# A change to a kernel

A Trainium2 kernel in Tile for eight cores. Each change is traced through the code before it is run; then its result is given, and at the end why.

## The inputs

The reference program's inputs, by name, type and shape, before any split over the cores:

~~~text
x: bfloat16 [64, 256, 256]
ctx_768: bfloat16 [64, 120, 192]
L0_xattn_Wq: bfloat16 [256, 256]
L0_xattn_Wk: bfloat16 [192, 256]
L0_xattn_Wv: bfloat16 [192, 256]
L0_xattn_Wo: bfloat16 [256, 256]
L0_xattn_bo: bfloat16 [256]
L0_ffn_ln1_g: bfloat16 [256]
L0_ffn_ln1_b: bfloat16 [256]
L0_ffn_w1: bfloat16 [1024, 256]
L0_ffn_b1: bfloat16 [1024]
L0_ffn_ln2_g: bfloat16 [1024]
L0_ffn_ln2_b: bfloat16 [1024]
L0_ffn_w2: bfloat16 [256, 1024]
L0_ffn_b2: bfloat16 [256]
~~~

## The kernel

This version passes the check below.

~~~python
from concourse import mybir
from concourse import bass
from concourse.libnrt import PhysicalAddress, get_dma_mask_from_physical, logical_to_physical_core_id
F32 = mybir.dt.float32
BF = mybir.dt.bfloat16
FH = mybir.dt.float16
ACT = mybir.ActivationFunctionType
OP = mybir.AluOpType
AX = mybir.AxisListType
ENG = mybir.EngineType
NCORES = 8
NG = 4
MAGIC = 1536.0
SCALE = 32.0 ** -0.5
EPS = 1e-5
def input_shard_spec():
    ax = ("core_a", "core_b", "hbm")
    return {"x": (ax, None, None), "ctx_768": (ax, None, None)}
def kernel(tc, ins, outs):
    nc = tc.nc
    V, S, T, G = nc.vector, nc.scalar, nc.tensor, nc.gpsimd
    out = outs[0]
    x, ctx = ins["x"], ins["ctx_768"]
    from contextlib import ExitStack
    with ExitStack() as st:
        cp = st.enter_context(tc.sbuf_pool(name="const", bufs=1))
        wp = st.enter_context(tc.sbuf_pool(name="work", bufs=2))
        pbig = st.enter_context(tc.psum_pool(name="pbig", bufs=2))
        pmid = st.enter_context(tc.psum_pool(name="pmid", bufs=2))
        ptr = st.enter_context(tc.psum_pool(name="ptr", bufs=2))
        recv = cp.tile([128, 8, NG, 1024], BF, name="recv")
        cc = st.enter_context(
            tc.collective(replica_groups=[list(range(NCORES))], shared_outs=[recv[:]], sems=NG)
        )
        pid = nc.sync.partition_id()
        cc.wait_entry_barrier(synchronizes=[recv[:]])
        xt = []
        for g in range(NG):
            t = cp.tile([128, 4, 256], BF, name=f"xt{g}")
            xt.append(t)
        def load_x(g):
            nc.sync.dma_start(
                out=xt[g][:].rearrange("p (b j) d -> p b (j d)", b=2),
                in_=x[2 * g : 2 * g + 2].rearrange("b (p j) d -> p b (j d)", p=128),
            )
        load_x(0)
        ctxs = cp.tile([120, 8, 192], BF, name="ctxs")
        S.dma_start(out=ctxs[:], in_=ctx[:].rearrange("b s d -> s b d"))
        wq = cp.tile([128, 2, 256], BF, name="wq")
        wk = cp.tile([128, 2, 256], BF, name="wk")
        wv = cp.tile([128, 2, 256], BF, name="wv")
        wo = cp.tile([128, 2, 256], BF, name="wo")
        for wt, nm in ((wk, "L0_xattn_Wk"), (wv, "L0_xattn_Wv")):
            S.dma_start(out=wt[:, 0, :], in_=ins[nm][0:128, :])
            S.dma_start(out=wt[0:64, 1, :], in_=ins[nm][128:192, :])
        nc.sync.dma_start(out=wq[:], in_=ins["L0_xattn_Wq"][:].rearrange("(k p) n -> p k n", p=128))
        wst = wp.tile([128, 2, 2048], BF, tag="wst", name="wst", bufs=1)
        w1s = wst[:, 0, :].rearrange("p (c d) -> p c d", c=8)
        w2s = wst[:, 1, :].rearrange("p (j h) -> p j h", j=2)
        load_x(1)
        nc.sync.dma_start(out=w1s, in_=ins["L0_ffn_w1"][:].rearrange("(c p) d -> p c d", p=128))
        nc.sync.dma_start(out=w2s, in_=ins["L0_ffn_w2"][:].rearrange("(j p) h -> p j h", p=128))
        nc.sync.dma_start(out=wo[:], in_=ins["L0_xattn_Wo"][:].rearrange("(k p) n -> p k n", p=128))
        bo_pad = cp.tile([128, 256], BF, name="bo_pad")
        b1_pad = cp.tile([128, 1024], BF, name="b1_pad")
        G.memset(bo_pad[:], 0.0)
        G.memset(b1_pad[:], 0.0)
        nc.sync.dma_start(out=bo_pad[0:1, :], in_=ins["L0_xattn_bo"][None, :])
        load_x(2)
        load_x(3)
        b2bc = cp.tile([128, 256], BF, name="b2bc")
        g1bc = cp.tile([128, 256], BF, name="g1bc")
        b1bc = cp.tile([128, 256], BF, name="b1bc")
        g2bc = cp.tile([128, 1024], BF, name="g2bc")
        be2bc = cp.tile([128, 1024], BF, name="be2bc")
        nc.sync.dma_start(out=b2bc[:], in_=ins["L0_ffn_b2"][None, :].to_broadcast([128, 256]))
        nc.sync.dma_start(out=g1bc[:], in_=ins["L0_ffn_ln1_g"][None, :].to_broadcast([128, 256]))
        nc.sync.dma_start(out=b1bc[:], in_=ins["L0_ffn_ln1_b"][None, :].to_broadcast([128, 256]))
        nc.sync.dma_start(out=g2bc[:], in_=ins["L0_ffn_ln2_g"][None, :].to_broadcast([128, 1024]))
        nc.sync.dma_start(out=be2bc[:], in_=ins["L0_ffn_ln2_b"][None, :].to_broadcast([128, 1024]))
        nc.sync.dma_start(out=b1_pad[0:1, :], in_=ins["L0_ffn_b1"][None, :])
        G.memset(wk[64:128, 1, :], 0.0)
        G.memset(wv[64:128, 1, :], 0.0)
        identb = cp.tile([128, 128], BF, name="identb")
        identh = cp.tile([128, 128], FH, name="identh")
        G.memset(identb[:], 0.0)
        G.affine_select(out=identb[:], in_=identb[:], compare_op=OP.not_equal, fill=1.0, base=0,
                        pattern=[[-1, 128]], channel_multiplier=1)
        V.tensor_copy(identh[:], identb[:])
        onesf = cp.tile([128, 128], F32, name="onesf")
        V.memset(onesf[:], 1.0)
        e0 = cp.tile([128, 128], BF, name="e0")
        G.memset(e0[:], 0.0)
        G.memset(e0[0:1, :], 1.0)
        mhalf = cp.tile([128, 4], F32, name="mhalf")
        G.memset(mhalf[:], -0.5)
        vaug = cp.tile([120, 8, 8, 33], BF, name="vaug")
        G.memset(vaug[:, :, :, 32:33], 1.0)
        ctxT = cp.tile([128, 2, 960], BF, name="ctxT")
        G.memset(ctxT[64:128, 1, :], 0.0)
        for k, w in ((0, 128), (1, 64)):
            ps = ptr.tile([128, 8, 128], BF, tag="tr", name="ps_ctxT")
            for b in range(8):
                T.transpose(ps[0:w, b, 0:120], ctxs[:, b, k * 128 : k * 128 + w], identb[0:120, 0:120])
            V.tensor_copy(ctxT[0:w, k, :].rearrange("p (b s) -> p b s", b=8), ps[0:w, :, 0:120])
        KT = cp.tile([128, 2, 960], BF, name="KT")
        for m in range(2):
            for hf in range(2):
                ps = pmid.tile([128, 512], F32, tag="mid", name="ps_K")
                for k in range(2):
                    T.matmul(ps[:, 0:480], wk[:, k, m * 128 : (m + 1) * 128],
                             ctxT[:, k, hf * 480 : (hf + 1) * 480], start=(k == 0), stop=(k == 1))
                S.copy(KT[:, m, hf * 480 : (hf + 1) * 480], ps[:, 0:480])
        for b2 in range(4):
            ps = pmid.tile([128, 512], F32, tag="mid", name="ps_V")
            for bb in range(2):
                b = 2 * b2 + bb
                for k in range(2):
                    T.matmul(ps[0:120, bb * 256 : (bb + 1) * 256], ctxT[:, k, b * 120 : (b + 1) * 120],
                             wv[:, k, :], start=(k == 0), stop=(k == 1))
            V.tensor_copy(vaug[:, 2 * b2 : 2 * b2 + 2, :, 0:32],
                          ps[0:120, :].rearrange("p (b h d) -> p b h d", b=2, h=8))
        recs = cp.tile([128, 16, 8], F32, name="recs")
        x1 = cp.tile([128, 16, 256], F32, name="x1")
        def ln_stats(src4, vscale, veps, tag):
            st_ = wp.tile([128, 4, 6], F32, tag=tag + "st", name="st_")
            mv = wp.tile([128, 4, 2], F32, tag=tag + "mv", name="mv")
            for t in range(4):
                V.bn_stats(st_[:, t, :], src4[:, t, :])
            for t in range(4):
                V.bn_aggr(mv[:, t, :], st_[:, t, :])
            ve = wp.tile([128, 4], F32, tag=tag + "ve", name="ve")
            V.tensor_scalar(ve[:], mv[:, :, 1], vscale, veps, op0=OP.mult, op1=OP.add)
            r = wp.tile([128, 4], F32, tag=tag + "r", name="r")
            G.tensor_tensor(r[:], ve[:], mhalf[:], op=OP.pow)
            nmr = wp.tile([128, 4], F32, tag=tag + "nmr", name="nmr")
            V.scalar_tensor_tensor(nmr[:], mv[:, :, 0], -1.0, r[:], op0=OP.mult, op1=OP.mult)
            return r, nmr
        stt_ = {}
        def attn1(g):
            r, nmr = ln_stats(xt[g], 1.0, EPS, "a")
            xh = wp.tile([128, 4, 256], BF, tag="xh", name="xh")
            for t in range(4):
                G.tensor_scalar(xh[:, t, :], xt[g][:, t, :], r[:, t : t + 1], nmr[:, t : t + 1],
                                op0=OP.mult, op1=OP.add)
            ps = ptr.tile([128, 2, 512], BF, tag="tr", name="ps_xT")
            for k in range(2):
                for t in range(4):
                    T.transpose(ps[:, k, t * 128 : (t + 1) * 128], xh[:, t, k * 128 : (k + 1) * 128], identb[:])
            xT = wp.tile([128, 2, 512], BF, tag="xT", name="xT")
            V.tensor_copy(xT[:], ps[:])
            qT = wp.tile([128, 2, 512], BF, tag="qT", name="qT")
            for m in range(2):
                pq = pmid.tile([128, 512], F32, tag="mid", name="pq")
                for k in range(2):
                    T.matmul(pq[:], wq[:, k, m * 128 : (m + 1) * 128], xT[:, k, :], start=(k == 0), stop=(k == 1))
                S.copy(qT[:, m, :], pq[:])
            stt_[g] = [qT]
        def attn2(g):
            qT = stt_[g][0]
            pts = []
            stt_[g].append(pts)
            for m in range(2):
                for i in range(2):
                    sc = pbig.tile([128, 2, 512], F32, tag="big", name="sc")
                    for b in range(2):
                        for hh in range(2):
                            r0 = 32 * (2 * i + hh)
                            T.matmul(sc[0:120, hh, b * 256 : (b + 1) * 256],
                                     KT[r0 : r0 + 32, m, (2 * g + b) * 120 : (2 * g + b + 1) * 120],
                                     qT[r0 : r0 + 32, m, b * 256 : (b + 1) * 256], start=True, stop=True)
                    pt = wp.tile([120, 2, 512], BF, tag="pt", name="pt", bufs=6)
                    S.activation(pt[:], sc[0:120], ACT.Exp, scale=SCALE)
                    pts.append(pt)
        def attn3(g):
            pts = stt_[g][1]
            at = wp.tile([128, 4, 256], BF, tag="at", name="at")
            for t in range(4):
                pv = ptr.tile([128, 512], F32, tag="tr", name="pv")
                for h in range(8):
                    T.matmul(pv[:, h * 33 : (h + 1) * 33], pts[h // 2][:, h % 2, t * 128 : (t + 1) * 128],
                             vaug[:, 2 * g + t // 2, h, :], start=True, stop=True)
                pvv = pv[:, 0:264].rearrange("p (h e) -> p h e", h=8)
                rec = recs[:, 4 * g + t, :]
                V.reciprocal(rec, pvv[:, :, 32])
                V.tensor_tensor(at[:, t, :].rearrange("p (h e) -> p h e", h=8), pvv[:, :, 0:32],
                                rec.unsqueeze(2).to_broadcast([128, 8, 32]), op=OP.mult)
            ps = ptr.tile([128, 2, 512], BF, tag="tr", name="ps_aT")
            for k in range(2):
                for t in range(4):
                    T.transpose(ps[:, k, t * 128 : (t + 1) * 128], at[:, t, k * 128 : (k + 1) * 128], identb[:])
            aT = wp.tile([128, 2, 512], BF, tag="aT", name="aT")
            S.copy(aT[:], ps[:])
            for tt in range(2):
                po = pmid.tile([128, 512], F32, tag="mid", name="po")
                for j in range(2):
                    t = 2 * tt + j
                    o = po[:, j * 256 : (j + 1) * 256]
                    for k in range(2):
                        T.matmul(o, aT[:, k, t * 128 : (t + 1) * 128], wo[:, k, :], start=(k == 0), stop=False)
                    T.matmul(o, e0[:], bo_pad[:], start=False, stop=True)
                V.tensor_tensor(x1[:, 4 * g + 2 * tt : 4 * g + 2 * tt + 2, :],
                                po[:].rearrange("p (j d) -> p j d", j=2), xt[g][:, 2 * tt : 2 * tt + 2, :], op=OP.add)
            G.tensor_tensor(xt[g][:], x1[:, 4 * g : 4 * g + 4, :], b2bc[:].unsqueeze(1).to_broadcast([128, 4, 256]),
                            op=OP.add)
        w1T = cp.tile([128, 2, 1024], FH, name="w1T")
        w2T = cp.tile([128, 8, 256], BF, name="w2T")
        g2s = cp.tile([128, 1024], BF, name="g2s")
        swv = cp.tile([128, 4], F32, name="swv")
        def ffn_weights():
            wsum = wp.tile([128, 2], F32, tag="wsum", name="wsum")
            tq = wp.tile([128, 2, 2048], FH, tag="tq", name="tq", bufs=1)
            for wi in range(2):
                S.activation(tq[:, wi, :], wst[:, wi, :], ACT.Abs, accum_out=wsum[:, wi : wi + 1])
            ps = ptr.tile([128, 512], F32, tag="tr", name="ps_ws")
            T.matmul(ps[:, 0:2], onesf[:], wsum[:], start=True, stop=True)
            V.tensor_scalar(swv[:, 0:2], ps[:, 0:2], 1.0 / 262144.0, 1e-5, op0=OP.mult, op1=OP.max)
            V.reciprocal(swv[:, 2:4], swv[:, 0:2])
            for wi in range(2):
                V.tensor_scalar(tq[:, wi, :], wst[:, wi, :], swv[:, 2 + wi : 3 + wi], MAGIC, op0=OP.mult, op1=OP.add)
                V.tensor_scalar(tq[:, wi, :], tq[:, wi, :], MAGIC + 1.0, MAGIC - 1.0, op0=OP.min, op1=OP.max)
                if wi == 0:
                    t3 = tq[:, 0, :].rearrange("p (c d) -> p c d", c=8)
                    for k in range(2):
                        ps = ptr.tile([128, 1024], FH, tag="tr", name="ps_w1")
                        for c in range(8):
                            T.transpose(ps[:, c * 128 : (c + 1) * 128], t3[:, c, k * 128 : (k + 1) * 128], identh[:])
                        V.tensor_scalar(w1T[:, k, :], ps[:], -MAGIC, None, op0=OP.add)
                else:
                    t3 = tq[:, 1, :].rearrange("p (j h) -> p j h", j=2)
                    for q in range(2):
                        ps = ptr.tile([128, 4, 256], FH, tag="tr", name="ps_w2")
                        for c in range(4):
                            for j in range(2):
                                T.transpose(ps[:, c, j * 128 : (j + 1) * 128],
                                            t3[:, j, (4 * q + c) * 128 : (4 * q + c + 1) * 128], identh[:])
                        V.tensor_scalar(w2T[:, 4 * q : 4 * q + 4, :], ps[:], -MAGIC, None, op0=OP.add)
            G.tensor_scalar(g2s[:], g2bc[:], 32.0, 0.0, op0=OP.mult, op1=OP.add)
        fs = {}
        def ffn0(g):
            xg = x1[:, 4 * g : 4 * g + 4, :]
            r, nmr = ln_stats(xg, 1.0 + EPS, EPS * EPS, "f")
            z = wp.tile([128, 4, 256], FH, tag="xh", name="z")
            for t in range(4):
                G.tensor_scalar(z[:, t, :], xg[:, t, :], r[:, t : t + 1], nmr[:, t : t + 1], op0=OP.mult, op1=OP.add)
            G.tensor_tensor(z[:], z[:], g1bc[:].unsqueeze(1).to_broadcast([128, 4, 256]), op=OP.mult)
            h = wp.tile([128, 4, 256], FH, tag="at", name="h")
            V.tensor_tensor(h[:], z[:], b1bc[:].unsqueeze(1).to_broadcast([128, 4, 256]), op=OP.add)
            am = wp.tile([128, 4], F32, tag="am", name="am")
            V.tensor_reduce(am[:], h[:], axis=AX.X, op=OP.max, apply_absolute_value=True)
            a1 = wp.tile([128, 4], F32, tag="a1", name="a1")
            V.tensor_scalar(a1[:], am[:], EPS, 1.0 / 127.0, op0=OP.max, op1=OP.mult)
            s1 = wp.tile([128, 4], F32, tag="s1", name="s1")
            V.reciprocal(s1[:], a1[:])
            a1w = wp.tile([128, 4], F32, tag="a1w", name="a1w")
            V.tensor_scalar(a1w[:], a1[:], swv[:, 0:1], None, op0=OP.mult)
            for t in range(4):
                V.tensor_scalar(h[:, t, :], h[:, t, :], s1[:, t : t + 1], MAGIC, op0=OP.mult, op1=OP.add)
                V.tensor_scalar(h[:, t, :], h[:, t, :], -MAGIC, a1w[:, t : t + 1], op0=OP.add, op1=OP.mult)
            ps = ptr.tile([128, 2, 512], FH, tag="tr", name="ps_hT")
            for k in range(2):
                for t in range(4):
                    T.transpose(ps[:, k, t * 128 : (t + 1) * 128], h[:, t, k * 128 : (k + 1) * 128], identh[:])
            hT = wp.tile([128, 2, 512], FH, tag="aT", name="hT")
            S.copy(hT[:], ps[:])
            fs[("hT", g)] = hT
        def ffn1(i):
            hT = fs[("hT", i // 4)]
            t = i % 4
            pu = pbig.tile([128, 1024], F32, tag="big", name="pu")
            for hf in range(2):
                o = pu[:, hf * 512 : (hf + 1) * 512]
                for k in range(2):
                    T.matmul(o, hT[:, k, t * 128 : (t + 1) * 128], w1T[:, k, hf * 512 : (hf + 1) * 512],
                             start=(k == 0), stop=False)
                T.matmul(o, e0[:], b1_pad[:, hf * 512 : (hf + 1) * 512], start=False, stop=True)
            u = wp.tile([128, 1024], FH, tag="u", name="u", bufs=3)
            su = wp.tile([128, 8], F32, tag="su", name="su", bufs=6)
            S.activation(u[:], pu[:], ACT.Gelu, accum_out=su[:, 0:1])
            junk = wp.tile([128, 1024], FH, tag="junk", name="junk", bufs=1)
            S.activation(junk[:], u[:], ACT.Square, accum_out=su[:, 1:2])
            fs[("u", i)] = (u, su)
        def ffn2(i):
            u, su = fs[("u", i)]
            V.tensor_scalar(su[:, 2:3], su[:, 0:1], -1.0 / 1024.0, None, op0=OP.mult)
            V.scalar_tensor_tensor(su[:, 3:4], su[:, 2:3], su[:, 0:1], su[:, 1:2], op0=OP.mult, op1=OP.add)
            V.tensor_scalar(su[:, 3:4], su[:, 3:4], 0.0, 1024.0 * EPS, op0=OP.max, op1=OP.add)
            G.tensor_tensor(su[:, 4:5], su[:, 3:4], mhalf[:, 0:1], op=OP.pow)
            V.tensor_scalar(u[:], u[:], su[:, 2:3], su[:, 4:5], op0=OP.add, op1=OP.mult)
            hg = wp.tile([128, 1024], FH, tag="hg", name="hg", bufs=3)
            G.tensor_tensor(hg[:], u[:], g2s[:], op=OP.mult)
            V.tensor_tensor(hg[:], hg[:], be2bc[:], op=OP.add)
            fs[("hg", i)] = hg
        def ffn3(i):
            hg = fs[("hg", i)]
            am2 = wp.tile([128, 4], F32, tag="am2", name="am2", bufs=6)
            V.tensor_reduce(am2[:, 0:1], hg[:], axis=AX.X, op=OP.max, apply_absolute_value=True)
            V.tensor_scalar(am2[:, 1:2], am2[:, 0:1], EPS, 1.0 / 127.0, op0=OP.max, op1=OP.mult)
            V.reciprocal(am2[:, 2:3], am2[:, 1:2])
            V.tensor_tensor(am2[:, 3:4], am2[:, 1:2], swv[:, 1:2], op=OP.mult)
            if i % 4:
                S.activation(hg[:], hg[:], ACT.Copy, scale=am2[:, 2:3], bias=MAGIC)
            else:
                V.tensor_scalar(hg[:], hg[:], am2[:, 2:3], MAGIC, op0=OP.mult, op1=OP.add)
            fs[("am", i)] = am2
        def ffn4(i):
            hg, am2 = fs[("hg", i)], fs[("am", i)]
            ps = ptr.tile([128, 1024], FH, tag="tr", name="ps_q2")
            for c in range(8):
                T.transpose(ps[:, c * 128 : (c + 1) * 128], hg[:, c * 128 : (c + 1) * 128], identh[:])
            q2T = wp.tile([128, 8, 128], BF, tag="q2T", name="q2T")
            S.activation(q2T[:].rearrange("p c d -> p (c d)"), ps[:], ACT.Copy, bias=-MAGIC)
            py = pmid.tile([128, 512], F32, tag="mid", name="py")
            for c in range(8):
                T.matmul(py[:, 0:256], q2T[:, c, :], w2T[:, c, :], start=(c == 0), stop=(c == 7))
            ot = xt[i // 4][:, i % 4, :]
            V.scalar_tensor_tensor(ot, py[:, 0:256], am2[:, 3:4], ot, op0=OP.mult, op1=OP.add)
        oview = out[:].rearrange("(r b) (p j) d -> p r b (j d)", r=8, p=128)
        def send(g):
            cc.remote_dma_broadcast_einops(recv[:, :, g, :], xt[g][:].rearrange("p t d -> p (t d)"),
                                           remote_sem=cc.sems[g], repeat="R p f -> S p R f")
        def store(g):
            cc.wait_inc(cc.sems[g], 16, acquire=[recv[:, :, g, :]])
            for b in range(2):
                nc.sync.dma_start(out=oview[:, :, 2 * g + b, :], in_=recv[:, :, g, b * 512 : (b + 1) * 512],
                                  cond=(pid == 0))
        attn1(0)
        for g in range(NG):
            if g + 1 < NG:
                attn1(g + 1)
            attn2(g)
            if g == 0:
                ffn_weights()
            if g > 0:
                attn3(g - 1)
        ffn0(0)
        attn3(NG - 1)
        for sstep in range(16 + 3):
            if sstep - 3 >= 0:
                ffn4(sstep - 3)
                if (sstep - 3) % 4 == 3:
                    send((sstep - 3) // 4)
            if 0 <= sstep - 2 < 16:
                ffn3(sstep - 2)
            if 0 <= sstep - 1 < 16:
                ffn2(sstep - 1)
            if sstep < 16:
                if sstep % 4 == 1 and sstep // 4 + 1 < NG:
                    ffn0(sstep // 4 + 1)
                ffn1(sstep)
            if sstep >= 10 and (sstep - 10) % 4 == 0:
                store((sstep - 10) // 4)
        store(NG - 1)
~~~

## The check

Each version is built for the chip and then run in the instruction-level simulator with its race detector on. The run must end, and the outputs must be finite and agree with the reference within bounds. A version can fail by a data race, a semaphore race, a deadlock, NaN or inf, wrong values, a read of memory that it has not written, or a refusal by the build. The simulator fills memory that was never written with NaN and refuses most reads of bytes that still belong to an earlier tile. Tile gives a tile its slot at its first write; tiles of one tag take their slots in the order in which the code first writes them, while other ready work may be reordered; a deadlock over slots is found when the kernel is built.

## Change 1, to the kernel above

~~~diff
--- before.py
+++ after.py
@@ -237,13 +237,18 @@
                         V.tensor_scalar(w2T[:, 4 * q : 4 * q + 4, :], ps[:], -MAGIC, None, op0=OP.add)
             G.tensor_scalar(g2s[:], g2bc[:], 32.0, 0.0, op0=OP.mult, op1=OP.add)
         fs = {}
-        def ffn0(g):
+        def ffn0a(g):
             xg = x1[:, 4 * g : 4 * g + 4, :]
             r, nmr = ln_stats(xg, 1.0 + EPS, EPS * EPS, "f")
             z = wp.tile([128, 4, 256], FH, tag="xh", name="z")
             for t in range(4):
                 G.tensor_scalar(z[:, t, :], xg[:, t, :], r[:, t : t + 1], nmr[:, t : t + 1], op0=OP.mult, op1=OP.add)
+            fs[("z", g)] = z
+        def ffn0b(g):
+            z = fs[("z", g)]
             G.tensor_tensor(z[:], z[:], g1bc[:].unsqueeze(1).to_broadcast([128, 4, 256]), op=OP.mult)
+        def ffn0c(g):
+            z = fs[("z", g)]
             h = wp.tile([128, 4, 256], FH, tag="at", name="h")
             V.tensor_tensor(h[:], z[:], b1bc[:].unsqueeze(1).to_broadcast([128, 4, 256]), op=OP.add)
             am = wp.tile([128, 4], F32, tag="am", name="am")
@@ -254,6 +259,9 @@
             V.reciprocal(s1[:], a1[:])
             a1w = wp.tile([128, 4], F32, tag="a1w", name="a1w")
             V.tensor_scalar(a1w[:], a1[:], swv[:, 0:1], None, op0=OP.mult)
+            fs[("h", g)] = (h, s1, a1w)
+        def ffn0d(g):
+            h, s1, a1w = fs[("h", g)]
             for t in range(4):
                 V.tensor_scalar(h[:, t, :], h[:, t, :], s1[:, t : t + 1], MAGIC, op0=OP.mult, op1=OP.add)
                 V.tensor_scalar(h[:, t, :], h[:, t, :], -MAGIC, a1w[:, t : t + 1], op0=OP.add, op1=OP.mult)
@@ -287,7 +295,7 @@
             V.tensor_scalar(su[:, 3:4], su[:, 3:4], 0.0, 1024.0 * EPS, op0=OP.max, op1=OP.add)
             G.tensor_tensor(su[:, 4:5], su[:, 3:4], mhalf[:, 0:1], op=OP.pow)
             V.tensor_scalar(u[:], u[:], su[:, 2:3], su[:, 4:5], op0=OP.add, op1=OP.mult)
-            hg = wp.tile([128, 1024], FH, tag="hg", name="hg", bufs=3)
+            hg = wp.tile([128, 1024], FH, tag="hg", name="hg", bufs=4)
             G.tensor_tensor(hg[:], u[:], g2s[:], op=OP.mult)
             V.tensor_tensor(hg[:], hg[:], be2bc[:], op=OP.add)
             fs[("hg", i)] = hg
@@ -333,21 +341,25 @@
                 ffn_weights()
             if g > 0:
                 attn3(g - 1)
-        ffn0(0)
+        parts = (ffn0a, ffn0b, ffn0c, ffn0d)
+        for f in parts:
+            f(0)
         attn3(NG - 1)
-        for sstep in range(16 + 3):
-            if sstep - 3 >= 0:
+        for sstep in range(16 + 5):
+            if sstep >= 3 and sstep - 3 < 16:
                 ffn4(sstep - 3)
-                if (sstep - 3) % 4 == 3:
-                    send((sstep - 3) // 4)
+            if sstep >= 7 and (sstep - 7) % 4 == 0 and sstep < 16:
+                send((sstep - 7) // 4)
             if 0 <= sstep - 2 < 16:
                 ffn3(sstep - 2)
             if 0 <= sstep - 1 < 16:
                 ffn2(sstep - 1)
             if sstep < 16:
-                if sstep % 4 == 1 and sstep // 4 + 1 < NG:
-                    ffn0(sstep // 4 + 1)
+                if sstep // 4 + 1 < NG:
+                    parts[sstep % 4](sstep // 4 + 1)
                 ffn1(sstep)
-            if sstep >= 10 and (sstep - 10) % 4 == 0:
-                store((sstep - 10) // 4)
-        store(NG - 1)
+            if sstep >= 11 and (sstep - 11) % 4 == 0 and sstep < 19:
+                store((sstep - 11) // 4)
+        send(3)
+        store(2)
+        store(3)
~~~

### Trace

1. The diff, in order.
 - `ffn0` is cut into `ffn0a` (statistics, `z`, tag `xh`), `ffn0b` (`z *= g1bc`), `ffn0c` (`h`, tag `at`; `am`, `a1`, `s1`, `a1w`) and `ffn0d` (quantise `h`, transpose into `ps_hT`, copy to `hT`, tag `aT`). Handles pass through `fs[("z", g)]` and `fs[("h", g)]`.
 - `hg` goes from 3 to 4 buffers.
 - Group 0's four parts run in sequence before `attn3(NG - 1)`.
 - The loop runs 21 trips; `ffn4` gets an upper bound; `send` moves one trip later; `parts[sstep % 4]` issues one part per trip.
 - `store` starts at trip 11 and stops before 19; `send(3)`, `store(2)`, `store(3)` follow the loop.

2. Names across the split. `ffn0a` ends with `fs[("z", g)] = z`, which both `ffn0b` and `ffn0c` fetch. `ffn0c` ends with `fs[("h", g)] = (h, s1, a1w)`, and `ffn0d` unpacks that tuple in the same order. The rest of `ffn0d` needs `h`, `s1`, `a1w`, `g`, `identh`, all bound. `r` and `nmr` are used only in `ffn0a`; `am` and `a1` only in `ffn0c`. No name is left unbound, and no operand changes engine or memory.

3. Which part runs when? The guard is `sstep // 4 + 1 < NG`. Trip 0 runs `ffn0a(1)`, trip 1 `ffn0b(1)`, trip 2 `ffn0c(1)`, trip 3 `ffn0d(1)`. Trips 4 to 7 serve group 2 and trips 8 to 11 group 3. At trip 12, `12 // 4 + 1` is 4, so nothing runs. `ffn1(4)` at trip 4 reads `fs[("hT", 1)]`, set at trip 3; `ffn1(8)` reads the one set at trip 7; `ffn1(12)` the one set at trip 11. `ffn1(0)` reads `hT` of group 0, set before the loop. Every key exists one trip before its first use.

4. Does `ffn0a(1)` read x1 that is written? `attn3(1)` writes `x1[:, 4:8, :]` in the attention loop, well before trip 0. Groups 2 and 3 are likewise written by `attn3(2)` and `attn3(3)`, both ahead of the loop. `swv`, read by `ffn0c`, comes from `ffn_weights()` at g = 0. Closed.

5. Tag `xh`, two slots. First writes run xh0, xh1, xh2, xh3, z0, z1, z2, z3. z1 opens at trip 0 and is last read at trip 2; z2 opens at trip 4. z0's last reader, `ffn0c(0)`, precedes the loop. At no point are more than two of them needed, and no reader of an older tile waits on a newer one.

6. Tag `at`, two slots: at0, at1, at2, h0, at3, h1, h2, h3. h1 opens at trip 2. h0's last reader is the transpose of `ffn0d(0)`; at3's last is the transpose in `attn3(3)`; both precede trip 0. h1 ends at trip 3, h2 opens at trip 6. Closed by those reads. `s1` and `a1w` now live from one trip to the next, but their tags have two slots and the next pair opens four trips later.

7. Tag `aT` is tighter: aT0, aT1, aT2, hT0, aT3, hT1, hT2, hT3. hT1 is first written at trip 3 by `S.copy(hT[:], ps[:])`, before `ffn1(3)`, the last reader of hT0. Can that wait close a cycle? The other slot was aT3's, whose matmuls in `attn3(3)` precede the loop. Even if hT1 had to take hT0's slot, it would need `ffn1(3)`, which needs `pu` (tag `big`), `u` number 3 and `su`. Slot reuse for `u` number 3 needs `ffn2(0)` from trip 1, done without hT1. hT2 at trip 7 has hT0's slot, free after trip 3; hT3 at trip 11 has hT1's, free after trip 7. No cycle is formed.

8. Tag `tr` in PSUM, two slots of one bank each. At trip 3 the order is `ps_q2` of `ffn4(0)`, then `ps_hT(1)`. `ps_q2` is released by the `S.activation` to `q2T`; `ps_hT` by the hT copy. Neither release needs a later `tr` tile. Tags `mid` and `big` keep their order.

9. Tag `hg`: `ffn2(i)` writes at trip i+1, `ffn4(i)` reads last at trip i+3. At trip 3, hg0 is read out, hg1 is quantised and hg2 opens: three live at most, four slots. `su` and `am2` keep six. More slots cannot create a wait.

10. Space for the extra 2048 bytes. Constants per partition: `recv` 65,536, `x1` 16,384, `xt` 8,192, the rest about 39,300, near 129,500. Work: `wst` 8,192, `tq` 8,192, `pt` 12,288, six two-slot 2 KiB tags 24,576 (`xh`, `xT`, `qT`, `at`, `aT`, `q2T`), `u` 6,144, `junk` 2,048, `hg` 8,192, near 69,600, plus under 2,000 of small tiles. The total is about 201,000. The Trainium skill's SBUF page gives about 208 KiB usable, 212,992 bytes, so some 11 KiB remains. Closed.

11. Sends. The condition `sstep >= 7 and (sstep - 7) % 4 == 0 and sstep < 16` holds at 7, 11, 15, giving groups 0, 1, 2. `ffn4(0..3)` are issued at trips 3 to 6, so `xt[0]` is complete in program order before `send(0)`; `ffn4(8..11)` at trips 11 to 14 precede `send(2)`. Trip 7's `ffn4(4)` writes `xt[1]`, a different tile. `send(3)` follows trip 18, where `ffn4(15)` is issued. Each group is sent exactly once; Tile derives the read-after-write on `xt[g]`.

12. Does any later line write a sent `xt[g]`? In the step loop only `ffn4` of the same group writes it, all earlier. No overwrite while the remote transfer reads.

13. Stores. `sstep >= 11`, step 4, below 19: trips 11 and 15, groups 0 and 1. After the loop come `send(3)`, `store(2)`, `store(3)`. Each group is stored once, each after its own send: 0 at 7 then 11, 1 at 11 then 15, 2 at 15 then the tail, 3 in the tail. At trip 11 `send(1)` stands before `store(0)`, and each store follows its own send, so a wait on the sync queue never stands ahead of the send it needs. Could two increments meet one wait? Each group has its own `cc.sems[g]` and the single wait for 16 with `acquire=[recv[:, :, g, :]]`.

14. Trip ends. `ffn4`: 3 to 18 cover 0 to 15. `ffn3`: 2 to 17. `ffn2`: 1 to 16. `ffn1`: 0 to 15. Trips 19 and 20 issue nothing, since 19 fails both `sstep < 16` and `sstep < 19`. All sixteen tiles complete.

15. Weighing. No fault was found. The riskiest new access is the write of hT1 at trip 3 while hT0 still has `ffn1(3)` to serve; it closes because aT3 is already finished and `ffn1(3)` does not depend on hT1. Arithmetic per tile is unchanged. The forecast is that the version passes.

Verdict before the run: it passes the check (chance of passing: 91 in 100).

### Result

The version passed the check.

## Why change 1 passed

A near version deadlocked:

~~~text
concourse.bass_interp.DeadlockException: Deadlock detected!
 Core 1 deadlocked waiting for Sem97 (barrier_Pool_Activation_PE_DVE_SP_release), sem=0 is_ge 1 in instruction I-3019
 Core 1 deadlocked waiting for Sem97 (barrier_Pool_Activation_PE_DVE_SP_release), sem=0 is_ge 1 in instruction I-3021
~~~

From that version to this one:

~~~diff
--- before.py
+++ after.py
@@ -359,5 +359,5 @@
                     parts[sstep % 4](sstep // 4 + 1)
                 ffn1(sstep)
-            if sstep >= 11 and (sstep - 11) % 4 == 0 and sstep < 20:
+            if sstep >= 11 and (sstep - 11) % 4 == 0 and sstep < 19:
                 store((sstep - 11) // 4)
         send(3)
~~~

The easiest place to break was the store schedule, now split between the loop and the tail. `sstep >= 11 and (sstep - 11) % 4 == 0 and sstep < 19` lets only trips 11 and 15 through, giving `store(0)` and `store(1)`. The tail adds `send(3)`, `store(2)` and `store(3)`, so each group is stored exactly once. Each `store` runs `cc.wait_inc(cc.sems[g], 16, acquire=[recv[:, :, g, :]])`.

The settled facts decide the case. `wait_inc` declares that the semaphore will gain a count. One `repeat=` broadcast adds 2 from each of 8 senders, 16 in all. Every announced count is waited for at the end. One send and one store per group balance at 16.

With `sstep < 20`, trip 19 passes as well: (19 - 11) // 4 is 2, so `store(2)` runs there and again in the tail. Group 2 then announces 32 on its semaphore while its single send, at trip 15, brings 16. The missing 16 never arrives.

The message prints only Core 1 at a barrier release, Sem97 at 0, in I-3019 and I-3021. That an engine short of group 2's count holds that barrier back is likely; the message does not name it. The bound is the only line that differs.

On a chip. No chip run of this version is shown, and a pass in the simulator leaves that open.

The trace in hindsight. The forecast was right. Step 13 decided it: stores at trips 11 and 15, then the tail, with "Each group is stored once". Step 14 covers the same edge by noting that 19 fails `sstep < 19`; the near run shows what happens when it does not. Step 15 ranked the hT1 slot as the riskiest access, although the near run shows the store count to be a place where one number breaks the kernel. The recount agrees: constants about 129,440 bytes, large work tiles 69,632, sends at 7, 11 and 15. The pass settles the slot-order doubts of steps 5 to 9 for the build and the simulator only.

To carry over. When collective stores are moved between a loop and its tail, list the group stored at every trip and in the tail, and check that each semaphore's announced total equals what its sends deliver, here 16 per group.
